# A change to a kernel

A Trainium2 kernel in raw Bass for eight cores. Each change is traced through the code before it is run; then its result is given, and at the end why.

## The inputs

From the reference program:

~~~python
kernel_name = 'mk_rec_standalone_d1_rec_r8_6b3016'
~~~

The reference program's inputs, by name, type and shape, before any split over the cores:

~~~text
r_x: float32 [512, 40, 64]
L0_rec_Wq0: float32 [128, 64]
L0_rec_Wk0: float32 [128, 64]
L0_rec_Wv0: float32 [128, 64]
L0_rec_Wr0: float32 [128, 64]
L0_rec_lnw0: float32 [128]
L0_rec_lnb0: float32 [128]
L0_rec_Wq1: float32 [128, 128]
L0_rec_Wk1: float32 [128, 128]
L0_rec_Wv1: float32 [128, 128]
L0_rec_Wr1: float32 [128, 128]
L0_rec_lnw1: float32 [128]
L0_rec_lnb1: float32 [128]
L0_rec_Wq2: float32 [128, 128]
L0_rec_Wk2: float32 [128, 128]
L0_rec_Wv2: float32 [128, 128]
L0_rec_Wr2: float32 [128, 128]
L0_rec_lnw2: float32 [128]
L0_rec_lnb2: float32 [128]
L0_rec_Wf: float32 [1, 5120]
L0_rec_bf: float32 [1]
~~~

## The kernel

This version passes the check below. Parts that the changes do not touch are left out, as marked.

~~~python
import concourse.bass as bass
from concourse import mybir
from contextlib import ExitStack
CORES = 8
B, F, E0, D, H, HD, LAYERS = 512, 40, 64, 128, 2, 64, 3
SAMPLES = B // CORES
Q, K, V, R = range(4)
SPT = 3
P = SPT * F
ROWS = -(-SAMPLES // SPT)
TILES = 4
STREAM_TILES = [3, 4, 4, 4, 4, 3]
STREAMS = len(STREAM_TILES)
STREAM_START = [sum(STREAM_TILES[:s]) for s in range(STREAMS)]
assert sum(STREAM_TILES) == ROWS and max(STREAM_TILES) == TILES
SPG = SPT * TILES
TOK = TILES * P
TH = TILES * H
UNITS = STREAMS * LAYERS
LAYER_WEIGHTS = {0: 1, 2: 2}
SCORES_WEIGHTS = {1: 1, 3: 2}
READ_OUT_SLOT = 3
WIDE = 128
PAD = P - F
X_BUFS, PAD_BUFS, NORM_BUFS = 4, 2, 4
EPS = 1e-5
W_SCALE = 64.0
P_SCALE = 64.0
S_SCALE = 1.0 / HD ** 0.5 / W_SCALE
def build(nc, x, w0_qk, w0_vr, w12, ln, read_out, out):
    f32 = mybir.dt.float32
    f16 = mybir.dt.float16
    ALU = mybir.AluOpType
    ACT = mybir.ActivationFunctionType
    AX = mybir.AxisListType
    ctx = ExitStack()
    with ctx:
        def sb(name, shape, dt=f32):
            return ctx.enter_context(nc.sbuf_tensor(name, shape, dt))
        def pb(name, banks=1):
            return ctx.enter_context(nc.psum_tensor(name, [128, banks * 512], f32))
        def sem(name):
            return ctx.enter_context(nc.semaphore(name))
        ident = sb("ident", [128, 128])
        centred = sb("centred", [128, 128])
        minus_ident = sb("minus_ident", [128, 128], f16)
        in_sample = sb("in_sample", [P, SPT])
        minus_half = sb("minus_half", [P, TILES])
        warm = sb("warm", [128, 1])
        zeros = sb("zeros", [128, 512], f16)
        w0_qk_in = sb("w0_qk_in", [D, 2, 2 * E0])
        w0_vr_in = sb("w0_vr_in", [2 * E0, 2 * D])
        w12_in = sb("w12_in", [D, LAYERS - 1, 4, D])
        ln_in = sb("ln_in", [D, 2, LAYERS - 1])
        affine = sb("affine", [D, LAYERS - 1, D])
        w_qk = sb("w_qk", [D, 2, D])
# ... lines 57 to 62 left out
        wf_sum = sb("wf_sum", [P, 1])
# ... lines 64 to 66 left out
        neg_bf = sb("neg_bf", [P, 1])
        x_t = sb("x_t", [2 * E0, ROWS * P])
        x0 = sb("x0", [2 * E0, STREAMS, TOK + WIDE - P], f16)
        x_hi = sb("x_hi", [D, X_BUFS, TOK + WIDE - P], f16)
        x_lo = sb("x_lo", [D, X_BUFS, TOK + WIDE - P], f16)
        q_hi = sb("q_hi", [D, PAD_BUFS, PAD + SPG * P], f16)
        q_lo = sb("q_lo", [D, PAD_BUFS, PAD + SPG * P], f16)
        y_hi = sb("y_hi", [D, H, TOK], f16)
        y_lo = sb("y_lo", [D, H, TOK], f16)
        v_hi = sb("v_hi", [P, 2, TILES, D], f16)
        v_lo = sb("v_lo", [P, 2, TILES, D], f16)
        smax = sb("smax", [P, TH])
        shifted = sb("shifted", [P, TH, F])
        expd = sb("expd", [P, 2, TH, F])
        ssum = sb("ssum", [P, TH])
        rsum = sb("rsum", [P, TH])
        rsum_own = sb("rsum_own", [P, 2, TH, SPT])
        probs = sb("probs", [P, TH, SPT, F])
        pt_hi = sb("pt_hi", [P, 2, TH, WIDE], f16)
        pt_lo = sb("pt_lo", [P, 2, TH, WIDE], f16)
        o_sb = sb("o_sb", [P, 2, TILES, D])
        stats = sb("stats", [P, 2, TILES, 6])
        mean_var = sb("mean_var", [P, NORM_BUFS, TILES, 2])
        var_eps = sb("var_eps", [P, 2, TILES])
        neg_mean = sb("neg_mean", [P, 2, TILES])
        rstd = sb("rstd", [P, NORM_BUFS, TILES])
        normed = sb("normed", [P, STREAMS, TILES, D])
        weighed = sb("weighed", [P, 2, TILES, D])
        dot_terms = sb("dot_terms", [P, 2, TILES, D])
        dots = sb("dots", [P, ROWS])
        centred_dots = sb("centred_dots", [P, ROWS])
        neg_z = sb("neg_z", [P, ROWS])
        e_y = sb("e_y", [ROWS, SPT])
        d_y = sb("d_y", [ROWS, SPT])
        y_out = sb("y_out", [ROWS, SPT])
        y_ps = pb("y_ps", H)
        vr_ps = pb("vr_ps", 2)
        pt_ps = pb("pt_ps", 2)
        s_ps, xt_ps = pb("s_ps"), pb("xt_ps")
        w_ps = xt_ps
        def a_view(l):
            if l == 0:
                return vr_ps[:].rearrange("p (h c) -> p h c", h=H)[:, :, 0:D]
            return w_ps[:, 0:H * D].rearrange("p (h d) -> p h d", h=H)
# ... lines 111 to 118 left out
        masks_built = sem("masks_built")
# ... lines 120 to 135 left out
        wf_ready = sem("wf_ready")
# ... lines 137 to 149 left out
        rsum_done = sem("rsum_done")
        rsum_own_done = sem("rsum_own_done")
        probs_done = [sem("probs_a_done"), sem("probs_b_done")]
        pt_ready = [sem("pta_ready"), sem("ptb_ready")]
        pt_hi_copied = [sem("pta_hi_copied"), sem("ptb_hi_copied")]
        pt_lo_copied = sem("pt_lo_copied")
        vr_ready = sem("vr_ready")
        v_hi_copied = sem("v_hi_copied")
        v_lo_copied = sem("v_lo_copied")
        o_ready = sem("o_ready")
        relu_done = sem("relu_done")
        stats_done = sem("stats_done")
        mean_var_done = sem("mean_var_done")
        var_eps_done = sem("var_eps_done")
        neg_mean_done = sem("neg_mean_done")
        rstd_done = sem("rstd_done")
        normed_done = sem("normed_done")
        weighed_done = sem("weighed_done")
        dots_done = sem("dots_done")
        dve_dots_done = sem("dve_dots_done")
        centred_done = sem("centred_done")
        z_done = sem("z_done")
        logits_ready = sem("logits_ready")
# ... lines 173 to 177 left out
        def layer(k):
            return k // STREAMS
        def stream(k):
            return k % STREAMS
        def exists(k):
            return 0 <= k < UNITS
        def last_layer(k):
            return layer(k) == LAYERS - 1
        def tiles(k):
            return STREAM_TILES[stream(k)]
        def over_slots(slot):
            for k in range(-1, UNITS + 2):
                slot(k)
        def pe_subtracts(k):
            return 1 < k < STREAMS
        def loaded_once(k):
            return k < 3
        def at_once(k):
            return layer(k) > 0 and k < UNITS - 1
        def first_inputs(k):
            return [n for n in (2 * k + 2, 2 * k + 3) if 0 <= n < STREAMS]
        def to_normalise(k):
            return [n for n in (k - 3, k - 2) if exists(n) and (n < UNITS - 2) == (n == k - 3)]
        def dve_dots(k):
            return tiles(k) if k == UNITS - 1 else 2
        def to_sum(k):
            return [n for n in (k - 4,) if k < UNITS and exists(n) and last_layer(n)]
        def to_centre(k):
            return [n for n in (k - 4,) if k < UNITS and exists(n) and last_layer(n)]
        def x_lo_wait(engine, k):
            if layer(k) == 0:
                engine.wait_ge(x0_lo_copied, k + 1)
            else:
                engine.wait_ge(x_lo_copied, k - STREAMS + 1)
        def x_of(buf, k):
            return buf[:, k % (STREAMS if layer(k) == 0 else X_BUFS), :]
        def x_columns(buf, k):
            return x_of(buf, k)[:, 0:tiles(k) * P]
        def x_tile(buf, k, t):
            return x_of(buf, k)[:, t * P:t * P + WIDE]
        def q_columns(buf, k):
            n = tiles(k) * SPT
            return buf[:, k % PAD_BUFS, PAD:PAD + n * P].rearrange("p (n w) -> p n w", w=P)[:, :, 0:F]
        def q_window(buf, k, n):
            at = PAD + n * P - n % SPT * F
            return buf[:, k % PAD_BUFS, at:at + WIDE]
        def by_sample(ap, n):
            return ap.rearrange("p (n f) -> p n f", n=n)
        def pt_view(k):
            nt = tiles(k)
            return pt_ps[0:P, :].rearrange("p (h c) -> p h c", h=2)[:, :, 0:nt * P].rearrange("p h (a f) -> p h a f", f=P)
        def vr_banks(k):
            return y_ps if k == UNITS - 1 else vr_ps
        def vr_view(n, k):
            nt = tiles(k)
            return vr_banks(k)[0:P, :].rearrange("p (t n d) -> p t n d", n=2, d=D)[:, 0:nt, n, :]
        x_loads = ((0, 1), (1, 2), (2, 3), (3, 4), (4, STREAMS))
        def x_part(k):
            return slice(0, E0) if loaded_once(k) else slice(0, 2 * E0)
        @block.sync
        def _(sp):
            def load_x(i):
                first, end = x_loads[i]
                stop = STREAM_START[end] if end < STREAMS else ROWS
                cols = slice(STREAM_START[first] * P, stop * P)
                sp.dma_start(x_t[x_part(first), cols], x[x_part(first), cols]).then_inc(x_loaded[i], 16)
            def load_w12(l):
                sp.dma_start(w12_in[:, l - 1, :, :].rearrange("p n d -> p (n d)"),
                             w12[:, (l - 1) * 4 * D:l * 4 * D]).then_inc(w12_loaded[l - 1], 16)
# ... lines 247 to 260 left out
        def _(pool):
            pool.memset(ident[:], 0.0).then_inc(masks_set, 1)
            pool.memset(in_sample[:], P_SCALE).then_inc(masks_set, 1)
            pool.memset(minus_half[:], -0.5).then_inc(masks_built, 1)
            pool.wait_ge(masks_set, 2)
            pool.affine_select(out=ident[:], in_=ident[:], compare_op=ALU.not_equal, fill=1.0, base=0,
                               pattern=[[-1, 128]], channel_multiplier=1).then_inc(masks_built, 1)
            pool.affine_select(out=in_sample[:], in_=in_sample[:], compare_op=ALU.is_ge, fill=0.0, base=0,
                               pattern=[[-F, SPT]], channel_multiplier=1).then_inc(masks_set, 1)
            pool.wait_ge(masks_set, 3)
            pool.affine_select(out=in_sample[:], in_=in_sample[:], compare_op=ALU.is_ge, fill=0.0, base=F - 1,
                               pattern=[[F, SPT]], channel_multiplier=-1).then_inc(masks_built, 1)
            pool.wait_ge(masks_built, 3)
            pool.affine_select(out=centred[:], in_=ident[:], compare_op=ALU.is_ge, fill=-1.0, base=D - 2,
                               pattern=[[0, 128]], channel_multiplier=-1).then_inc(masks_built, 1)
            pool.tensor_scalar(minus_ident[:], ident[:], -1.0, None, ALU.mult).then_inc(masks_built, 1)
            pool.memset(x_hi[:], 1.0).then_inc(x_hi_padded, 1)
            def copy_x0_lo(k):
                if k == 3:
                    pool.wait_ge(affine_built, 2 * (LAYERS - 1))
                if k == 4:
                    pool.wait_ge(probs_done[1], 1)
                pool.wait_ge(x0_lo_copied, k)
                pool.wait_ge(x_hi_copied, k + 1)
                at = STREAM_START[k] * P
                own = x_columns(x0, k)[E0:]
                pool.tensor_tensor(own, x_t[E0:, at:at + tiles(k) * P], own, ALU.subtract).then_inc(x0_lo_copied, 1)
                pool.wait_ge(x0_lo_copied, k + 1)
            def affine_matrices():
                pool.wait_ge(ln_loaded, 16)
                pool.wait_ge(masks_built, 4)
                for l in range(LAYERS - 1):
                    pool.tensor_scalar(affine[:, l, 0:D - 1], centred[:, 0:D - 1], ln_in[:, 0, l:l + 1], None, ALU.mult)\
                        .then_inc(affine_built, 1)
                    pool.tensor_copy(affine[:, l, D - 1:D], ln_in[:, 1, l:l + 1]).then_inc(affine_built, 1)
            def read_out_weights():
                pool.wait_ge(read_out_loaded, 16)
                wf, lnw, lnb = (read_out_in[:, n * D:(n + 1) * D] for n in range(3))
                pool.tensor_tensor(wf_scaled[:], wf, lnw, ALU.mult).then_inc(wf_step, 1)
                pool.tensor_tensor(wf_bias[:], wf, lnb, ALU.mult).then_inc(wf_step, 1)
                pool.wait_ge(wf_step, 2)
                pool.tensor_scalar(neg_wf_bias[:], wf_bias[:], -1.0, None, ALU.mult).then_inc(wf_step, 1)
                pool.tensor_scalar(neg_bf[:], read_out_in[:, 3 * D:], -1.0, None, ALU.mult).then_inc(wf_step, 1)
            def own_inverses(k):
                th = tiles(k) * H
                pool.wait_ge(rsum_done, k + 1)
                pool.tensor_tensor(rsum_own[:, k % 2, 0:th, :],
                                   rsum[:, 0:th].rearrange("p (a b) -> p a b", b=1).to_broadcast([P, th, SPT]),
                                   in_sample[:].rearrange("p (a b) -> p a b", a=1).to_broadcast([P, th, SPT]),
                                   ALU.mult).then_inc(rsum_own_done, 1)
            def normalise(k):
                nt = tiles(k)
# ... lines 313 to 341 left out
            def slot(k):
                one = k - 1
                if k == -1:
                    affine_matrices()
                if k < 1:
                    for n in first_inputs(k):
                        if not loaded_once(n):
                            copy_x0_lo(n)
                if exists(one):
                    own_inverses(one)
                    pool.wait_ge(rsum_own_done, one + 1)
                    normalise(one)
                if k == 1:
                    for n in first_inputs(k):
                        copy_x0_lo(n)
                if k == READ_OUT_SLOT:
                    read_out_weights()
                for n in to_normalise(k):
                    if last_layer(n) and dve_dots(n) < tiles(n):
                        weigh(n)
                    inverse_deviation(n)
                    if not last_layer(n):
                        apply_norm(n)
            over_slots(slot)
        @block.scalar
        def _(act):
# ... lines 368 to 371 left out
            def copy_x_hi(k):
                cols = tiles(k) * P
                if layer(k) == 0:
                    act.wait_ge(x_loaded[[i for i, (a, b) in enumerate(x_loads) if a <= k < b][0]], 16)
                    at = STREAM_START[k] * P
                    parts = x_part(k)
                    act.activation(x_columns(x0, k)[parts], x_t[parts, at:at + cols], ACT.Copy).then_inc(x_hi_copied, 1)
                else:
                    act.wait_ge(x_hi_padded, 1)
                    act.wait_ge(x_lo_padded, 1)
                    act.wait_ge(xt_ready, k - STREAMS + 1)
                    act.activation(x_columns(x_hi, k)[0:D - 1], xt_ps[0:D - 1, 0:cols], ACT.Copy).then_inc(x_hi_copied, 1)
            def spread(k):
# ... lines 385 to 391 left out
                for buf, q in ((x0, q_hi),) if layer(k) == 0 else ((x_hi, q_hi), (x_lo, q_lo)):
                    ins = act.activation(q_columns(q, k), by_sample(x_columns(buf, k), tiles(k) * SPT), ACT.Copy)
                ins.then_inc(q_done, 1)
            def a_high(l):
                act.wait_ge(a_ready, H * (l + 1))
                act.activation(a_hi[:, l, :, :], a_view(l), ACT.Copy, scale=W_SCALE).then_inc(a_hi_done, 1)
            def vr_weights_high(l):
                source = w0_vr_in[:] if l == 0 else w_ps[:, 2 * D:4 * D]
                if l == 0:
                    act.wait_ge(w0_loaded[1], 16)
                else:
                    act.wait_ge(layer_weights_ready, l)
                act.activation(vr_hi[:, l, :], source, ACT.Copy, scale=W_SCALE).then_inc(vr_hi_done, 1)
            def copy_qk(l):
                act.wait_ge(layer_weights_ready, l)
                act.activation(w_qk[:].rearrange("p n d -> p (n d)"), w_ps[:, 0:2 * D], ACT.Copy).then_inc(qk_copied, 1)
            def copy_y_hi(k, h):
                cols = tiles(k) * P
                act.wait_ge(y_ready, H * k + h + 1)
                if exists(k - 1):
                    act.wait_ge(scores_ready, k)
                act.activation(y_hi[:, h, 0:cols], y_ps[:, h * 512:h * 512 + cols], ACT.Copy).then_inc(y_hi_copied, 1)
            def copy_y0_lo(k):
                cols = tiles(k) * P
                act.wait_ge(y_low_ready, sum(pe_subtracts(n) for n in range(k + 1)))
                act.activation(y_lo[:, 0, 0:cols], y_ps[:, 0:cols], ACT.Copy).then_inc(y_lo_copied, 1)
            def exp(k):
                th = tiles(k) * H
                act.wait_ge(shift_done, k + 1)
                if exists(k - 2):
                    for done in probs_done:
                        act.wait_ge(done, k - 1)
                act.activation(expd[:, k % 2, 0:th, :], shifted[:, 0:th, :], ACT.Exp, scale=S_SCALE).then_inc(exp_done, 1)
            def copy_v_hi(k):
                act.wait_ge(vr_ready, k + 1)
                act.activation(v_hi[:, k % 2, 0:tiles(k), :], vr_view(0, k), ACT.Copy, scale=1.0 / P_SCALE)\
                    .then_inc(v_hi_copied, 1)
            def copy_pt_hi(k, half):
                nt = tiles(k)
                act.wait_ge(pt_ready[half], k + 1)
                if k == 0:
                    act.wait_ge(pt_padded, 2)
                act.activation(pt_hi[:, k % 2, half * nt:(half + 1) * nt, 0:P],
                               pt_view(k)[:, half, :, :], ACT.Copy)\
                    .then_inc(pt_hi_copied[half], 1)
            def relu(k, half):
                nt = tiles(k)
                of = slice(0, 2) if half == 0 else slice(2, nt)
                act.wait_ge(o_ready, 2 * k + half + 1)
                if exists(k - 2) and half == 0:
                    if last_layer(k - 2):
                        act.wait_ge(weighed_done, stream(k - 2) + 1)
                        act.wait_ge(dve_dots_done, stream(k - 2) + 1)
                    else:
                        act.wait_ge(normed_done, k - 1)
                act.activation(o_sb[:, k % 2, of, :], vr_view(1, k)[:, of, :], ACT.Relu).then_inc(relu_done, 1)
            def norm_terms(k):
                nt = tiles(k)
                act.wait_ge(mean_var_done, k + 1)
                if exists(k - 2):
                    act.wait_ge(rstd_done, k - 1)
                act.activation(var_eps[:, k % 2, 0:nt], mean_var[:, k % NORM_BUFS, 0:nt, 1], ACT.Copy, bias=EPS * W_SCALE ** 2)\
                    .then_inc(var_eps_done, 1)
                if not last_layer(k):
                    if exists(k - 2):
                        act.wait_ge(normed_done, k - 1)
                    act.activation(neg_mean[:, k % 2, 0:nt], mean_var[:, k % NORM_BUFS, 0:nt, 0], ACT.Copy, scale=-1.0).then_inc(neg_mean_done, 1)
            def sum_weighed(k):
                act.wait_ge(weighed_done, stream(k) + 1)
                for t in range(dve_dots(k), tiles(k)):
                    row = STREAM_START[stream(k)] + t
                    ins = act.activation(weighed[:, k % 2, t, :], weighed[:, k % 2, t, :], ACT.Copy,
                                         accum_out=dots[:, row:row + 1])
                ins.then_inc(dots_done, 1)
            def slot(k):
                now, after, one, two = k, k + 1, k - 1, k - 2
                if k == -1:
                    copy_x_hi(0)
                    a_high(0)
                    spread(0)
                if exists(two) and k < UNITS:
                    copy_v_hi(two)
                if k - 1 in SCORES_WEIGHTS:
                    a_high(SCORES_WEIGHTS[k - 1])
                for n in to_sum(k):
                    sum_weighed(n)
                if k == 0:
                    vr_weights_high(0)
                if k - 1 in LAYER_WEIGHTS:
                    copy_qk(LAYER_WEIGHTS[k - 1])
                    vr_weights_high(LAYER_WEIGHTS[k - 1])
                if exists(after) and after > 0:
                    spread(after)
                if exists(after):
                    copy_y_hi(after, 0)
                    copy_y_hi(after, 1)
                if k == -1:
                    copy_x_hi(1)
                if k == 0:
                    copy_x_hi(2)
                if k < UNITS:
                    for n in to_normalise(k):
                        norm_terms(n)
                if exists(now):
                    exp(now)
                if k == 0:
                    copy_x_hi(3)
                if k == 1:
                    copy_x_hi(4)
                    copy_x_hi(5)
# ... lines 502 to 507 left out
                if exists(after) and pe_subtracts(after):
                    copy_y0_lo(after)
                if exists(k + 2) and layer(k + 2) > 0:
                    copy_x_hi(k + 2)
                if exists(one) and k < UNITS:
                    copy_pt_hi(one, 0)
                    copy_pt_hi(one, 1)
                if k == UNITS - 1:
                    copy_v_hi(one)
                    sum_weighed(k - 3)
                    copy_v_hi(now)
                if k == UNITS:
                    sum_weighed(k - 3)
                    norm_terms(k - 3)
                    relu(one, 0)
                    relu(one, 1)
                    norm_terms(two)
                if k == UNITS + 1:
                    sum_weighed(k - 3)
                    norm_terms(two)
            over_slots(slot)
            act.wait_ge(logits_ready, 1)
            act.wait_ge(wf_step, 4)
            act.activation(e_y[:], s_ps[0:ROWS, 0:SPT], ACT.Exp, scale=1.0 / P_SCALE, bias=neg_bf[0:ROWS, :]).then_inc(y_exp, 1)
        @block.vector
        def _(dve):
            dve.memset(warm[:], 0.0).then_inc(warm_set, 1)
            dve.memset(zeros[:], 0.0).then_inc(zeros_set, 1)
            for s in range(STREAMS):
                dve.memset(x0[:, s, STREAM_TILES[s] * P:STREAM_TILES[s] * P + WIDE - P], 0.0).then_inc(x0_padded, 1)
            for part in (pt_hi, pt_lo):
                dve.memset(part[:, :, :, P:], 0.0).then_inc(pt_padded, 1)
            dve.memset(q_hi[:], 0.0).then_inc(q_hi_zeroed, 1)
            dve.memset(x_lo[:], 0.0).then_inc(x_lo_padded, 1)
            def zero_q_lo(n):
                dve.memset(q_lo[:, n, :], 0.0).then_inc(q_lo_zeroed, 1)
            def copy_x0_lo(k):
                at = STREAM_START[k] * P
                dve.wait_ge(x_hi_copied, k + 1)
                hi, lo = x_columns(x0, k)[0:E0], x_columns(x0, k)[E0:]
                dve.tensor_tensor(lo, x_t[0:E0, at:at + tiles(k) * P], hi, ALU.subtract).then_inc(x0_lo_copied, 1)
            def copy_x_lo(k):
                cols = tiles(k) * P
                dve.wait_ge(x_hi_copied, k + 1)
                dve.tensor_tensor(x_columns(x_lo, k)[0:D - 1], xt_ps[0:D - 1, 0:cols],
                                  x_columns(x_hi, k)[0:D - 1], ALU.subtract).then_inc(x_lo_copied, 1)
            def a_low(l):
                dve.wait_ge(a_hi_done, l + 1)
                dve.scalar_tensor_tensor(a_lo[:, l, :, :], a_view(l), W_SCALE, a_hi[:, l, :, :], ALU.mult, ALU.subtract)\
                    .then_inc(a_lo_done, 1)
            def vr_weights_low(l):
                source = w0_vr_in[:] if l == 0 else w_ps[:, 2 * D:4 * D]
                dve.wait_ge(vr_hi_done, l + 1)
                dve.scalar_tensor_tensor(vr_lo[:, l, :], source, W_SCALE, vr_hi[:, l, :], ALU.mult, ALU.subtract)\
                    .then_inc(vr_lo_done, 1)
            def copy_y_lo(k, first, end):
                cols = tiles(k) * P
                dve.wait_ge(y_hi_copied, H * k + end)
                dve.tensor_tensor(y_lo[:, first:end, 0:cols],
                                  y_ps[:].rearrange("p (h c) -> p h c", h=H)[:, first:end, 0:cols],
                                  y_hi[:, first:end, 0:cols], ALU.subtract).then_inc(y_lo_copied, end - first)
            def maxima(k):
                th = tiles(k) * H
# ... lines 571 to 573 left out
            def shift(k):
# ... lines 575 to 577 left out
                dve.tensor_tensor(shifted[:, 0:th, :], scores,
                                  smax[:, 0:th].rearrange("p (a b) -> p a b", b=1).to_broadcast([P, th, F]),
                                  ALU.subtract).then_inc(shift_done, 1)
            def sum_exps(k):
                th = tiles(k) * H
                dve.wait_ge(exp_done, k + 1)
                dve.tensor_reduce(ssum[:, 0:th], expd[:, k % 2, 0:th, :], AX.X, ALU.add).then_inc(sum_done, 1)
            def invert_sums(k):
                th = tiles(k) * H
                dve.wait_ge(sum_done, k + 1)
                if exists(k - 1):
                    dve.wait_ge(rsum_own_done, k)
                dve.reciprocal(rsum[:, 0:th], ssum[:, 0:th]).then_inc(rsum_done, 1)
            def copy_v_lo(k):
                nt = tiles(k)
                dve.wait_ge(v_hi_copied, k + 1)
                dve.scalar_tensor_tensor(v_lo[:, k % 2, 0:nt, :], vr_view(0, k), 1.0 / P_SCALE, v_hi[:, k % 2, 0:nt, :],
                                         ALU.mult, ALU.subtract).then_inc(v_lo_copied, 1)
            def copy_pt_lo(k, first, end):
                nt = tiles(k)
                lo, hi = (part[:, k % 2, 0:2 * nt, 0:P].rearrange("p (h a) f -> p h a f", h=2)[:, first:end, :, :]
                          for part in (pt_lo, pt_hi))
                for half in range(first, end):
                    dve.wait_ge(pt_hi_copied[half], k + 1)
                dve.tensor_tensor(lo, pt_view(k)[:, first:end, :, :], hi, ALU.subtract).then_inc(pt_lo_copied, end - first)
            def statistics(k):
                nt = tiles(k)
                for t in range(nt):
                    dve.wait_ge(relu_done, 2 * k + t // 2 + 1)
                    ins = dve.bn_stats(stats[:, k % 2, t, :], o_sb[:, k % 2, t, :])
                ins.then_inc(stats_done, 1)
            def sum_dots(k):
                dve.wait_ge(wf_step, 4)
                for t in range(dve_dots(k)):
                    row = STREAM_START[stream(k)] + t
                    ins = dve.scalar_tensor_tensor(dot_terms[:, k % 2, t, :], o_sb[:, k % 2, t, :], 1.0, wf_scaled[:],
                                                   ALU.mult, ALU.mult, accum_out=dots[:, row:row + 1])
                ins.then_inc(dve_dots_done, 1)
            def moments(k):
                nt = tiles(k)
                dve.wait_ge(stats_done, k + 1)
                if exists(k - NORM_BUFS) and not last_layer(k - NORM_BUFS):
                    dve.wait_ge(normed_done, k - NORM_BUFS + 1)
                for t in range(nt):
                    ins = dve.bn_aggr(mean_var[:, k % NORM_BUFS, t, :], stats[:, k % 2, t, :])
                ins.then_inc(mean_var_done, 1)
            def read_out_sums():
                dve.wait_ge(wf_step, 4)
                dve.tensor_reduce(wf_sum[:], wf_scaled[:], AX.X, ALU.add).then_inc(wf_ready, 1)
                dve.tensor_reduce(neg_wfb_sum[:], neg_wf_bias[:], AX.X, ALU.add).then_inc(wf_ready, 1)
            def rows_of(k):
                first = STREAM_START[stream(k)]
                return slice(first, first + tiles(k))
            def centre_dots(k):
                nt, s, rows = tiles(k), stream(k), rows_of(k)
                dve.wait_ge(mean_var_done, k + 1)
                dve.wait_ge(dve_dots_done, s + 1)
                if dve_dots(k) < nt:
                    dve.wait_ge(dots_done, s + 1)
                dve.wait_ge(wf_ready, 2)
                dve.scalar_tensor_tensor(centred_dots[:, rows], mean_var[:, k % NORM_BUFS, 0:nt, 0], wf_sum[:], dots[:, rows],
                                         ALU.mult, ALU.subtract).then_inc(centred_done, 1)
            def scale_dots(k):
                nt, s, rows = tiles(k), stream(k), rows_of(k)
                dve.wait_ge(centred_done, s + 1)
                dve.wait_ge(rstd_done, k + 1)
                dve.tensor_tensor(neg_z[:, rows], centred_dots[:, rows], rstd[:, k % NORM_BUFS, 0:nt], ALU.mult).then_inc(z_done, 1)
            def slot(k):
                now, after, one, two = k, k + 1, k - 1, k - 2
                if k == -1:
                    copy_x0_lo(0)
                    a_low(0)
                if exists(two) and k < UNITS:
                    copy_v_lo(two)
                if k - 1 in LAYER_WEIGHTS:
                    vr_weights_low(LAYER_WEIGHTS[k - 1])
                if k - 1 in SCORES_WEIGHTS:
# ... lines 655 to 674 left out
                if k in (1, 2):
                    zero_q_lo(k - 1)
                if exists(now):
                    sum_exps(now)
                if now == UNITS - 1:
                    invert_sums(now)
                if k == UNITS:
                    copy_pt_lo(one, 0, 1)
                    copy_pt_lo(one, 1, 2)
                    moments(k - 3)
                    sum_dots(k - 3)
                if exists(two):
                    statistics(two)
                if k == UNITS:
                    moments(two)
                if exists(two) and last_layer(two) and k < UNITS - 1:
                    sum_dots(two)
                if exists(now) and exists(after):
                    invert_sums(now)
                if exists(k + 2) and layer(k + 2) > 0:
                    copy_x_lo(k + 2)
                if exists(one) and k < UNITS:
                    if at_once(one):
                        copy_pt_lo(one, 0, 2)
                    else:
                        copy_pt_lo(one, 0, 1)
                        copy_pt_lo(one, 1, 2)
                if k == UNITS - 1:
                    copy_v_lo(one)
                    copy_v_lo(now)
                if k == UNITS + 1:
                    centre_dots(k - 5)
                    centre_dots(k - 4)
                    moments(two)
                    scale_dots(k - 5)
                    scale_dots(k - 4)
                    sum_dots(k - 3)
                    sum_dots(two)
                    centre_dots(k - 3)
                    centre_dots(two)
                    scale_dots(k - 3)
                    scale_dots(two)
            over_slots(slot)
            dve.wait_ge(y_exp, 1)
            dve.tensor_scalar(d_y[:], e_y[:], 1.0, None, ALU.add).then_inc(head_step, 1)
            dve.wait_ge(head_step, 1)
            dve.reciprocal(y_out[:], d_y[:]).then_inc(out_ready, 1)
        @block.tensor
        def _(pe):
            def warm_up(products):
                pe.wait_ge(zeros_set, 1)
                for _ in range(products):
                    pe.matmul(pt_ps[:, 0:512], zeros[:, 0:128], zeros[:], start=True, stop=True)
# ... lines 728 to 733 left out
            def affine_weights(l):
                pe.wait_ge(w12_loaded[l - 1], 16)
                pe.wait_ge(affine_built, 2 * l)
                pe.wait_ge(a_lo_done, l)
                w = w12_in[:, l - 1, :, :]
                for n in (Q, K):
                    pe.matmul(w_ps[:, n * D:(n + 1) * D], w[:, n, :], affine[:, l - 1, :], start=True, stop=True)
                pe.matmul(w_ps[:, 2 * D:4 * D], affine[:, l - 1, :], w[:, V:R + 1, :].rearrange("p n d -> p (n d)"),
                          start=True, stop=True).then_inc(layer_weights_ready, 1)
            def scores_weights(l):
                pe.wait_ge(qk_copied, l)
# ... lines 745 to 758 left out
            def project_keys(k):
                cols = tiles(k) * P
                l = layer(k)
                if k == 0:
                    pe.wait_ge(a_hi_done, 1)
                elif k % STREAMS == 0:
                    pe.wait_ge(a_lo_done, l + 1)
                pe.wait_ge(x_hi_copied, k + 1)
                x_lo_wait(pe, k)
                if k == 0:
                    for h in range(H):
                        pe.matmul(y_ps[:, h * 512:h * 512 + cols], a_hi[:, l, h, :], x_columns(x0, k), start=True, stop=False)
                    pe.wait_ge(a_lo_done, 1)
                    for h in range(H):
                        pe.matmul(y_ps[:, h * 512:h * 512 + cols], a_lo[:, l, h, :], x_columns(x0, k),
                                  start=False, stop=True).then_inc(y_ready, 1)
                    return
                for h in range(H):
                    if l == 0:
                        parts = ((a_hi[:, l, h, :], x_columns(x0, k)), (a_lo[:, l, h, :], x_columns(x0, k)))
                    else:
                        hi, lo = a_hi[:, l, h, :], a_lo[:, l, h, :]
                        parts = ((hi, x_columns(x_hi, k)), (lo, x_columns(x_hi, k)), (hi, x_columns(x_lo, k)))
                    for m, (a, xs) in enumerate(parts):
                        ins = pe.matmul(y_ps[:, h * 512:h * 512 + cols], a, xs, start=(m == 0), stop=(m == len(parts) - 1))
                    ins.then_inc(y_ready, 1)
            def subtract_y_high(k, h):
                cols = tiles(k) * P
                if k == 2:
                    pe.wait_ge(masks_built, 5)
                pe.wait_ge(y_hi_copied, H * k + h + 1)
                pe.matmul(y_ps[:, h * 512:h * 512 + cols], minus_ident[:], y_hi[:, h, 0:cols], start=False, stop=True,
                          skip_group_check=True).then_inc(y_low_ready, 1)
            def project_values(k):
                l = layer(k)
                if k % STREAMS == 0:
                    pe.wait_ge(vr_lo_done, l + 1)
                if k == 0:
                    pe.wait_ge(x0_padded, STREAMS)
                for t in range(tiles(k)):
                    if k == UNITS - 1 and t == 0:
                        pe.wait_ge(y_lo_copied, H * UNITS)
                    elif exists(k - 1) and t % 2 == 0 and k < UNITS - 1:
                        pe.wait_ge(relu_done, 2 * (k - 1) + t // 2 + 1)
                    if l == 0:
                        xs = x_tile(x0, k, t)
                        parts = ((xs, vr_hi[:, l, :]), (xs, vr_lo[:, l, :]))
                    else:
                        hi, lo = x_tile(x_hi, k, t), x_tile(x_lo, k, t)
                        parts = ((hi, vr_hi[:, l, :]), (hi, vr_lo[:, l, :]), (lo, vr_hi[:, l, :]))
                    for m, (xs, w) in enumerate(parts):
                        ins = pe.matmul(vr_banks(k)[:, t * 2 * D:(t + 1) * 2 * D], xs, w, start=(t % 2 == 0 and m == 0),
                                        stop=(m == len(parts) - 1), skip_group_check=True)
                ins.then_inc(vr_ready, 1)
            def scores(k):
                pe.wait_ge(y_hi_copied, H * (k + 1))
                pe.wait_ge(y_lo_copied, H * (k + 1))
                pe.wait_ge(q_done, k + 1)
                if exists(k - 1):
                    pe.wait_ge(shift_done, k)
                for t in range(tiles(k)):
                    for s in range(SPT):
                        n = t * SPT + s
                        hi, lo = (y[:, :, n * F:(n + 1) * F] for y in (y_hi, y_lo))
                        if layer(k) == 0:
                            xs = q_window(q_hi, k, n)
                            parts = ((xs, hi), (xs, lo))
                        else:
                            x_h, x_l = q_window(q_hi, k, n), q_window(q_lo, k, n)
                            parts = ((x_h, hi), (x_h, lo), (x_l, hi))
                        for m, (xs, y) in enumerate(parts):
                            ins = pe.matmul(s_ps[:, t * H * F:(t + 1) * H * F], xs, y,
                                            start=(s == 0 and m == 0), stop=(s == SPT - 1 and m == len(parts) - 1))
                ins.then_inc(scores_ready, 1)
            def transpose_probs(k):
                nt = tiles(k)
                if k == 0:
                    pe.wait_ge(masks_built, 4)
                for half in range(2):
                    pe.wait_ge(probs_done[half], k + 1)
                    if exists(k - 1):
                        pe.wait_ge(pt_lo_copied, 2 * k)
                    for a in range(nt):
                        ins = pe.transpose(pt_view(k)[:, half, a, :],
                                           probs[:, half * TILES + a, :, :].rearrange("p s f -> p (s f)"), ident[0:P, 0:P])
                    ins.then_inc(pt_ready[half], 1)
            def attend(k):
                nt = tiles(k)
                pe.wait_ge(v_hi_copied, k + 1)
                pe.wait_ge(v_lo_copied, k + 1)
                for a in range(2 * nt):
                    if a % nt == 0:
                        pe.wait_ge(pt_hi_copied[a // nt], k + 1)
                        pe.wait_ge(pt_lo_copied, 2 * k + (2 if at_once(k) else a // nt + 1))
                    t, h = a // H, a % H
                    d = slice(h * HD, (h + 1) * HD)
                    at = t * 2 * D + D + h * HD
                    for p, v in ((pt_hi, v_hi), (pt_hi, v_lo), (pt_lo, v_hi)):
                        ins = pe.matmul(vr_banks(k)[:, at:at + HD], p[:, k % 2, a, :], v[:, k % 2, t, d], start=False, stop=True, skip_group_check=True)
                    if a in (2 * H - 1, 2 * nt - 1):
                        ins.then_inc(o_ready, 1)
            def slot(k):
                now, after, one, two = k, k + 1, k - 1, k - 2
                if k == -1:
                    warm_up(3)
                    first_scores_weights()
                    warm_up(2)
                if exists(now):
                    scores(now)
                if exists(after):
                    project_keys(after)
                if k == -1:
                    warm_up(3)
                if exists(two) and k != UNITS:
                    attend(two)
                if exists(after) and pe_subtracts(after):
                    subtract_y_high(after, 0)
                if k + 2 >= STREAMS and exists(k + 2):
                    transpose_input(k + 2)
                if exists(one):
                    transpose_probs(one)
                if k == UNITS:
                    attend(two)
                if exists(one) and one != UNITS - 1:
                    project_values(one)
                if k == UNITS - 1:
                    project_values(now)
                if k in LAYER_WEIGHTS:
                    affine_weights(LAYER_WEIGHTS[k])
                if k in SCORES_WEIGHTS:
                    scores_weights(SCORES_WEIGHTS[k])
            over_slots(slot)
            pe.wait_ge(wf_ready, 2)
            to = s_ps[0:ROWS, 0:SPT]
            pe.matmul(to, neg_wfb_sum[:].to_broadcast([P, ROWS]), in_sample[:], start=True, stop=False)
            pe.wait_ge(z_done, STREAMS)
            pe.matmul(to, neg_z[:], in_sample[:], start=False, stop=True).then_inc(logits_ready, 1)
_PRE = "L0_rec_"
def kernel(**inputs):
    import numpy as _np
    import concourse.bacc as _bacc
    from concourse import mybir as _mybir
    from concourse.bass_utils import run_bass_kernel_spmd as _run
    def of(name, l):
        return _np.asarray(inputs[f"{_PRE}{name}{l}"])
    starts = [SPT * r for r in range(ROWS - 1)] + [SAMPLES - SPT]
    samples = _np.concatenate([_np.arange(r, r + SPT) for r in starts])
    x = _np.asarray(inputs["r_x"]).reshape(CORES, SAMPLES, F, E0)[:, samples]
    x = x.reshape(CORES, ROWS * P, E0).transpose(0, 2, 1)
    last = LAYERS - 1
    wf = _np.asarray(inputs[_PRE + "Wf"]).reshape(F, D)
    rows = [_np.broadcast_to(a, (P, a.shape[-1])) for a in (of("lnw", last), of("lnb", last), _np.asarray(inputs[_PRE + "bf"]))]
    shared = {
        "w0_qk": _np.concatenate([of(n, 0) for n in ("Wq", "Wq", "Wk", "Wk")], axis=1),
        "w0_vr": _np.concatenate([_np.concatenate([of(n, 0).T for n in ("Wv", "Wr")], axis=1)] * 2, axis=0),
        "w12": _np.concatenate([of(n, l).T for l in range(1, LAYERS) for n in ("Wq", "Wk", "Wv", "Wr")], axis=1),
        "ln": _np.stack([of(n, l) for n in ("lnw", "lnb") for l in range(last)], axis=1),
        "read_out": _np.concatenate([_np.concatenate([wf] * SPT, axis=0)] + rows, axis=1),
    }
    per_core = [{"x": _np.concatenate([x[c]] * 2, axis=0), **shared} for c in range(CORES)]
    per_core = [{"in_" + n: _np.ascontiguousarray(a) for n, a in arrays.items()} for arrays in per_core]
    nc = _bacc.Bacc("TRN2", target_bir_lowering=False, num_devices=CORES)
    args = [nc.dram_tensor(n, a.shape, _mybir.dt.from_np(a.dtype), kind="ExternalInput").ap() for n, a in per_core[0].items()]
    out = nc.dram_tensor("out_y", (ROWS, SPT), _mybir.dt.float32, kind="ExternalOutput").ap()
    build(nc, *args, out)
    r = _run(nc, per_core, core_ids=list(range(CORES)))
    kept = SPT * (ROWS - 1)
    y = [_np.concatenate([core["out_y"][:-1].reshape(kept, 1), core["out_y"][-1, kept - SAMPLES:].reshape(-1, 1)])
         for core in r.results]
    return _np.concatenate(y, axis=0)
~~~

## The check

Each version is built for the chip and then run in the instruction-level simulator with its race detector on. The run must end, and the outputs must be finite and agree with the reference within bounds. A version can fail by a data race, a semaphore race, a deadlock, NaN or inf, wrong values, a read of memory that it has not written, or a refusal by the build. The simulator fills memory that was never written with NaN and refuses most reads of bytes that still belong to an earlier tile.

## Change 1, to the kernel above

~~~diff
--- before.py
+++ after.py
@@ -44,6 +44,7 @@
         ident = sb("ident", [128, 128])
         centred = sb("centred", [128, 128])
         minus_ident = sb("minus_ident", [128, 128], f16)
+        minus_scaled = sb("minus_scaled", [P, 128], f16)
         in_sample = sb("in_sample", [P, SPT])
         minus_half = sb("minus_half", [P, TILES])
         warm = sb("warm", [128, 1])
@@ -93,9 +94,9 @@
         normed = sb("normed", [P, STREAMS, TILES, D])
         weighed = sb("weighed", [P, 2, TILES, D])
         dot_terms = sb("dot_terms", [P, 2, TILES, D])
-        dots = sb("dots", [P, ROWS])
-        centred_dots = sb("centred_dots", [P, ROWS])
-        neg_z = sb("neg_z", [P, ROWS])
+        dots = sb("dots", [P, ROWS + 1])
+        centred_dots = sb("centred_dots", [P, ROWS + 1])
+        neg_z = sb("neg_z", [P, ROWS + 1])
         e_y = sb("e_y", [ROWS, SPT])
         d_y = sb("d_y", [ROWS, SPT])
         y_out = sb("y_out", [ROWS, SPT])
@@ -156,6 +157,9 @@
         vr_ready = sem("vr_ready")
         v_hi_copied = sem("v_hi_copied")
         v_lo_copied = sem("v_lo_copied")
+        v_low_ready = sem("v_low_ready")
+        end_v_lo_copied = sem("end_v_lo_copied")
+        dots_padded = sem("dots_padded")
         o_ready = sem("o_ready")
         relu_done = sem("relu_done")
         stats_done = sem("stats_done")
@@ -274,6 +278,7 @@
             pool.affine_select(out=centred[:], in_=ident[:], compare_op=ALU.is_ge, fill=-1.0, base=D - 2,
                                pattern=[[0, 128]], channel_multiplier=-1).then_inc(masks_built, 1)
             pool.tensor_scalar(minus_ident[:], ident[:], -1.0, None, ALU.mult).then_inc(masks_built, 1)
+            pool.tensor_scalar(minus_scaled[:], ident[0:P, :], -P_SCALE, None, ALU.mult).then_inc(masks_built, 1)
             pool.memset(x_hi[:], 1.0).then_inc(x_hi_padded, 1)
             def copy_x0_lo(k):
                 if k == 3:
@@ -423,9 +428,13 @@
                         act.wait_ge(done, k - 1)
                 act.activation(expd[:, k % 2, 0:th, :], shifted[:, 0:th, :], ACT.Exp, scale=S_SCALE).then_inc(exp_done, 1)
             def copy_v_hi(k):
-                act.wait_ge(vr_ready, k + 1)
+                act.wait_ge(vr_ready, {UNITS - 2: UNITS, UNITS - 1: UNITS - 1}.get(k, k + 1))
                 act.activation(v_hi[:, k % 2, 0:tiles(k), :], vr_view(0, k), ACT.Copy, scale=1.0 / P_SCALE)\
                     .then_inc(v_hi_copied, 1)
+            def copy_end_v_lo(k):
+                act.wait_ge(v_low_ready, UNITS - k)
+                act.activation(v_lo[:, k % 2, 0:tiles(k), :], vr_view(0, k), ACT.Copy, scale=1.0 / P_SCALE)\
+                    .then_inc(end_v_lo_copied, 1)
             def copy_pt_hi(k, half):
                 nt = tiles(k)
                 act.wait_ge(pt_ready[half], k + 1)
@@ -475,6 +484,8 @@
                     a_high(SCORES_WEIGHTS[k - 1])
                 for n in to_sum(k):
                     sum_weighed(n)
+                if k == UNITS - 1:
+                    copy_v_hi(now)
                 if k == 0:
                     vr_weights_high(0)
                 if k - 1 in LAYER_WEIGHTS:
@@ -489,6 +500,8 @@
                     copy_x_hi(1)
                 if k == 0:
                     copy_x_hi(2)
+                if k == UNITS - 1:
+                    copy_end_v_lo(now)
                 if k < UNITS:
                     for n in to_normalise(k):
                         norm_terms(n)
@@ -514,11 +527,11 @@
                     copy_pt_hi(one, 1)
                 if k == UNITS - 1:
                     copy_v_hi(one)
+                    copy_end_v_lo(one)
                     sum_weighed(k - 3)
-                    copy_v_hi(now)
+                    norm_terms(two)
                 if k == UNITS:
                     sum_weighed(k - 3)
-                    norm_terms(k - 3)
                     relu(one, 0)
                     relu(one, 1)
                     norm_terms(two)
@@ -538,6 +551,7 @@
             for part in (pt_hi, pt_lo):
                 dve.memset(part[:, :, :, P:], 0.0).then_inc(pt_padded, 1)
             dve.memset(q_hi[:], 0.0).then_inc(q_hi_zeroed, 1)
+            dve.memset(dots[:, ROWS:], 0.0).then_inc(dots_padded, 1)
             dve.memset(x_lo[:], 0.0).then_inc(x_lo_padded, 1)
             def zero_q_lo(n):
                 dve.memset(q_lo[:, n, :], 0.0).then_inc(q_lo_zeroed, 1)
@@ -642,6 +656,23 @@
                 dve.wait_ge(centred_done, s + 1)
                 dve.wait_ge(rstd_done, k + 1)
                 dve.tensor_tensor(neg_z[:, rows], centred_dots[:, rows], rstd[:, k % NORM_BUFS, 0:nt], ALU.mult).then_inc(z_done, 1)
+            def pair_of(k, ap):
+                first = STREAM_START[stream(k)]
+                return ap[:, first:first + 2 * TILES].rearrange("p (n t) -> p n t", n=2)
+            def centre_pair(k):
+                at, s = k % NORM_BUFS, stream(k)
+                dve.wait_ge(mean_var_done, k + 2)
+                dve.wait_ge(dve_dots_done, s + 2)
+                dve.wait_ge(dots_done, min(s + 2, STREAMS - 1))
+                dve.wait_ge(wf_ready, 2)
+                dve.wait_ge(dots_padded, 1)
+                dve.scalar_tensor_tensor(pair_of(k, centred_dots), mean_var[:, at:at + 2, :, 0], wf_sum[:], pair_of(k, dots),
+                                         ALU.mult, ALU.subtract).then_inc(centred_done, 2)
+            def scale_pair(k):
+                at, s = k % NORM_BUFS, stream(k)
+                dve.wait_ge(centred_done, s + 2)
+                dve.wait_ge(rstd_done, k + 2)
+                dve.tensor_tensor(pair_of(k, neg_z), pair_of(k, centred_dots), rstd[:, at:at + 2, :], ALU.mult).then_inc(z_done, 2)
             def slot(k):
                 now, after, one, two = k, k + 1, k - 1, k - 2
                 if k == -1:
@@ -681,8 +712,6 @@
                 if k == UNITS:
                     copy_pt_lo(one, 0, 1)
                     copy_pt_lo(one, 1, 2)
-                    moments(k - 3)
-                    sum_dots(k - 3)
                 if exists(two):
                     statistics(two)
                 if k == UNITS:
@@ -700,20 +729,16 @@
                         copy_pt_lo(one, 0, 1)
                         copy_pt_lo(one, 1, 2)
                 if k == UNITS - 1:
-                    copy_v_lo(one)
-                    copy_v_lo(now)
+                    moments(two)
+                    sum_dots(two)
                 if k == UNITS + 1:
-                    centre_dots(k - 5)
-                    centre_dots(k - 4)
                     moments(two)
-                    scale_dots(k - 5)
-                    scale_dots(k - 4)
                     sum_dots(k - 3)
                     sum_dots(two)
-                    centre_dots(k - 3)
-                    centre_dots(two)
-                    scale_dots(k - 3)
-                    scale_dots(two)
+                    centre_pair(k - 5)
+                    scale_pair(k - 5)
+                    centre_pair(k - 3)
+                    scale_pair(k - 3)
             over_slots(slot)
             dve.wait_ge(y_exp, 1)
             dve.tensor_scalar(d_y[:], e_y[:], 1.0, None, ALU.add).then_inc(head_step, 1)
@@ -810,6 +835,15 @@
                         ins = pe.matmul(vr_banks(k)[:, t * 2 * D:(t + 1) * 2 * D], xs, w, start=(t % 2 == 0 and m == 0),
                                         stop=(m == len(parts) - 1), skip_group_check=True)
                 ins.then_inc(vr_ready, 1)
+            def subtract_v_high(k):
+                nt = tiles(k)
+                pe.wait_ge(masks_built, 6)
+                pe.wait_ge(v_hi_copied, {UNITS - 2: UNITS, UNITS - 1: UNITS - 1}[k])
+                for t in range(0, nt, 2):
+                    end = min(t + 2, nt)
+                    to = vr_banks(k)[:].rearrange("p (t n d) -> p t n d", n=2, d=D)[:, t:end, 0, :]
+                    ins = pe.matmul(to, minus_scaled[:], v_hi[:, k % 2, t:end, :], start=False, stop=True, skip_group_check=True)
+                ins.then_inc(v_low_ready, 1)
             def scores(k):
                 pe.wait_ge(y_hi_copied, H * (k + 1))
                 pe.wait_ge(y_lo_copied, H * (k + 1))
@@ -844,8 +878,11 @@
                     ins.then_inc(pt_ready[half], 1)
             def attend(k):
                 nt = tiles(k)
-                pe.wait_ge(v_hi_copied, k + 1)
-                pe.wait_ge(v_lo_copied, k + 1)
+                if k < UNITS - 2:
+                    pe.wait_ge(v_hi_copied, k + 1)
+                    pe.wait_ge(v_lo_copied, k + 1)
+                else:
+                    pe.wait_ge(end_v_lo_copied, UNITS - k)
                 for a in range(2 * nt):
                     if a % nt == 0:
                         pe.wait_ge(pt_hi_copied[a // nt], k + 1)
@@ -869,8 +906,12 @@
                     project_keys(after)
                 if k == -1:
                     warm_up(3)
+                if k == UNITS - 1:
+                    project_values(now)
                 if exists(two) and k != UNITS:
                     attend(two)
+                if k == UNITS - 1:
+                    subtract_v_high(now)
                 if exists(after) and pe_subtracts(after):
                     subtract_y_high(after, 0)
                 if k + 2 >= STREAMS and exists(k + 2):
@@ -882,7 +923,7 @@
                 if exists(one) and one != UNITS - 1:
                     project_values(one)
                 if k == UNITS - 1:
-                    project_values(now)
+                    subtract_v_high(one)
                 if k in LAYER_WEIGHTS:
                     affine_weights(LAYER_WEIGHTS[k])
                 if k in SCORES_WEIGHTS:
@@ -892,7 +933,7 @@
             to = s_ps[0:ROWS, 0:SPT]
             pe.matmul(to, neg_wfb_sum[:].to_broadcast([P, ROWS]), in_sample[:], start=True, stop=False)
             pe.wait_ge(z_done, STREAMS)
-            pe.matmul(to, neg_z[:], in_sample[:], start=False, stop=True).then_inc(logits_ready, 1)
+            pe.matmul(to, neg_z[:, 0:ROWS], in_sample[:], start=False, stop=True).then_inc(logits_ready, 1)
 _PRE = "L0_rec_"
 def kernel(**inputs):
     import numpy as _np
~~~

### Trace

1. The diff, hunk by hunk.
   - New SBUF tensor `minus_scaled` [P,128] f16. `dots`, `centred_dots` and `neg_z` grow to ROWS+1 columns.
   - New semaphores `v_low_ready`, `end_v_lo_copied`, `dots_padded`.
   - Pool: writes `minus_scaled` and raises `masks_built` to 6.
   - Act: `copy_v_hi` gets swapped `vr_ready` thresholds for units 16 and 17; new `copy_end_v_lo` writes `v_lo`. In slot 17, `copy_v_hi(17)` and `copy_end_v_lo(17)` come early and `copy_v_hi(16)`, `copy_end_v_lo(16)` late; `norm_terms(15)` moves from slot 18 to slot 17.
   - DVE: memset of `dots[:, ROWS:]`; `centre_pair`/`scale_pair` replace eight calls; `moments(15)` and `sum_dots(15)` move to slot 17; `copy_v_lo(16)` and `copy_v_lo(17)` go.
   - PE: new `subtract_v_high`; `attend` waits on `end_v_lo_copied` for 16 and 17; in slot 17 `project_values(17)` moves ahead of `attend(15)`; the last matmul slices `neg_z`.

2. Constants. UNITS = 18, STREAMS = 6, ROWS = 22, P = 120. Stream starts are 0, 3, 7, 11, 15, 19. Units 12 to 17 are the last layer; unit 17 has 3 tiles, unit 16 has 4.

3. `minus_scaled`. `masks_built` counts minus_half, ident, in_sample (3), centred (4), minus_ident (5), minus_scaled (6), and `pe.wait_ge(masks_built, 6)` covers the new write. As stationary operand it has K = 120 and M = 128; the moving `v_hi[:, k % 2, t:end, :]` has 120 partitions and up to 256 columns, inside one bank. Columns 120 to 127 are zero off the diagonal, so those output rows gain 0. Both operands are f16 in SBUF. Legal.

4. PSUM bits for the subtraction. `project_values` starts each bank with `start=(t % 2 == 0 and m == 0)` and writes 2*D columns per tile, setting the bits. `subtract_v_high` uses `start=False`, so it adds -64 * v_hi onto V. `copy_end_v_lo` then divides by 64, giving the residual. Values close. For unit 17 the target is `y_ps`, guarded by `pe.wait_ge(y_lo_copied, H * UNITS)` = 36, so the keys there have been read.

5. Counts of `vr_ready`. Units 0 to 15 give 16. PE slot 17 issues `project_values(17)` first (17), then `project_values(16)` (18). The map `{UNITS - 2: UNITS, UNITS - 1: UNITS - 1}` gives 18 for unit 16 and 17 for unit 17. `v_hi_copied` similarly reaches 17 with unit 17 and 18 with unit 16, which `subtract_v_high` uses. Consistent.

6. Deadlock in slot 17? PE: scores(17), project 17, attend 15, subtract 17, transpose_probs 16, project 16, subtract 16. Act: copy_v_hi 15, sum_weighed 13, copy_v_hi 17, copy_end_v_lo 17, norm_terms 14, exp 17, the left-out lines, copy_pt_hi 16, copy_v_hi 16, copy_end_v_lo 16, sum_weighed 14, norm_terms 15. `copy_end_v_lo(17)` waits `v_low_ready` 1, from PE after attend(15), which needs v_hi and v_lo of 15, both issued earlier than any wait on it. `project_values(16)` waits `relu_done` 31 and 32; relu(15) needs attend(15), already past. No cycle appears in the printed lines.

7. Slot reuse of `v_hi`. The buffer is `[P, 2, TILES, D]`, indexed `k % 2`; units 15 and 17 share slot 1. When may `copy_v_hi(17)` overwrite unit 15's values? In the old order PE ran attend(15) before project_values(17), so `vr_ready` 18 implied that attend(15) had completed, since the Trainium skill's TensorE page says matmuls start and complete in program order. The new order puts
   `if k == UNITS - 1: project_values(now)` above `if exists(two) and k != UNITS: attend(two)`.
   The 17th `vr_ready` therefore fires before attend(15) reads `v[:, k % 2, t, d]` from `v_hi` slot 1.

8. Does any other wait hold `copy_v_hi(17)` back? On Act its only wait is `act.wait_ge(vr_ready, 17)`. Earlier in that slot stand `copy_v_hi(15)`, waiting on `vr_ready` 16, and `sum_weighed(13)`, waiting on `weighed_done` 2; neither follows attend(15). The Act instruction that would follow it is relu(15), which waits on `o_ready`; it cannot stand earlier in printed code, and the left-out lines of the slot come after `exp(now)`, below `copy_v_hi(17)`. Slot 16 cannot contain a wait on attend(15), which PE issues only in slot 17. project_values(17) itself waits on `y_lo_copied` 36, which is upstream of attend(15). So Act's write to `v_hi[:, 1, 0:3, :]` and PE's reads of the same bytes in attend(15) are unordered.

9. A second reader is also exposed: DVE's `copy_v_lo(15)` reads `v_hi[:, 1]`, and `copy_v_hi(17)` has no wait on `v_lo_copied` 16. The PE wait for it sits in attend(15), after the increment that frees Act. The write of `v_lo` slot 1 by `copy_end_v_lo(17)`, by contrast, waits on `v_low_ready`, which lies behind attend(15); that one closes. Unit 16's slot 0 was last read by attend(14) in slot 16, before `vr_ready` 18; closed too.

10. `centre_pair(14)`: mean_var slots 2 and 3, rows 7 to 14, waits 16, 4, 4. `centre_pair(16)`: slots 0 and 1, rows 15 to 22. Tile 3 of slot 1 is left by unit 13's four-tile `moments`, so it is written; `dots` column 22 is memset to 0, and the final matmul takes `neg_z[:, 0:ROWS]`. The matching `rstd` column rests on `inverse_deviation`, left out. `dots_done` reaches 5 by sum_weighed of 12 to 16, matching `min(s + 2, STREAMS - 1)`. If the left-out calls centre 12 and 13 through `to_centre`, `centred_done` and `z_done` reach 6.

11. `moments(15)` in slot 17 follows `statistics(15)`, overwriting mean_var slot 3 after `normed_done` 12. `norm_terms(15)` waits `mean_var_done` 16. `sum_dots(15)` gives the fourth `dve_dots_done`. These close.

12. Weighing: the arithmetic, thresholds and pair views hold. The fault is steps 7 to 9: the moved projection releases `copy_v_hi(17)` into a buffer slot that attend(15) has still to read, immediately next on PE. It is unordered on every schedule. Wrong values could follow, but the race is met first. The forecast is a data race on `v_hi` slot 1.

Verdict before the run: it fails with a data race (chance of passing: 5 in 100).

### Result

The version failed with a data race.

~~~text
RaceCondition: Single-core race (core 0)
WRITE(v_hi) without proper synchronization with prior op READ(v_hi) which is DVE instruction #290, but this WRITE is only synchronized with DVE instructions through #280.
Prior Instruction I-1544 : DVE TensorScalarPtr wait:S[v_hi_copied]>=16 out=[dt.float16@v_lo_set+512:[[1024, 120], [1, 512]]] in=[dt.float32@vr_ps_set:[[1024, 120], [256, 4], [1, 128]], 0.015625, dt.float16@v_hi_set+512:[[1024, 120], [1, 512]]] op0=AluOpType.mult reverse0=False op1=AluOpType.subtract reverse1=False apply_transpose=False is_tensor_scalar_addr=False is_scalar_tensor_tensor=True is_tensor_tensor_scan=False negate_second_output=False  update:S[v_lo_copied]++1
Current Instruction I-918 : ACT Activation wait:S[vr_ready]>=17 out=[dt.float16@v_hi_set+512:[[1024, 120], [1, 384]]] in=[dt.float32@y_ps_set:[[1024, 120], [256, 3], [1, 128]], 0, 0.015625, 0] func=ActivationFunctionType.Copy  update:S[v_hi_copied]++1
~~~

## Trying a fix

Step 9 found the reported pair: I-1544 is DVE `copy_v_lo(15)`, the waiting read, and I-918 is Act `copy_v_hi(17)`, released by `vr_ready` 17. Step 7's reader is the same slot's other one. A wait for `o_ready` 32, the end of `attend(15)`, covers both.

~~~diff
--- before.py
+++ after.py
@@ -486,4 +486,5 @@
                     sum_weighed(n)
                 if k == UNITS - 1:
+                    act.wait_ge(o_ready, 2 * one)
                     copy_v_hi(now)
                 if k == 0:
~~~

Two `o_ready` counts per unit make 32 after `attend(15)`, which itself waits for `v_lo_copied` 16, so both readers of `v_hi` slot 1 precede the write. The new risk is a cycle: `attend(15)` needs `copy_v_hi(15)`, earlier on Act in this slot, and the probability copies of slot 16, so none appears. What remains is a second fault in the left-out `inverse_deviation`, `weigh` or relu lines, or in the padded pair views; that is a modest risk. Chance of passing: 85 in 100.

The patched version passed the check.

The run confirms that the wait ends the race and that no second fault shows in the simulator; the patched version was not run on a chip. The patch cures the fault: `2 * one` is 32, and both readers of `v_hi` slot 1 now precede the write. It gives up the overlap of `copy_v_hi(17)` with `attend(15)`. Issuing `project_values(now)` after `attend(two)` again would order them too, but would take back that move.

## Why change 1 failed

The rule that decides the case is that a wait orders a write only after what precedes the increment it counts. Before change 1, `project_values(17)` came after `attend(15)` and its waits, so the increment that released Act stood behind both readers.

The rule comes from the code and message. The Trainium skill's overview calls unsynchronised engine access a real hazard, so a chip could read unit 17's values as unit 15's; not run.

The trace in hindsight. The forecast of a data race on `v_hi` slot 1 was right. Steps 7 to 9 decided it, and they hold; step 9 named the pair reported. Steps 7 and 8 put PE's `attend(15)` forward as the first reader; that pair is real by the code, but the message does not name it. Steps 6 and 10 lean on left-out lines and say so. The patched version keeps the swapped thresholds, the PE subtraction and the pair views, so its pass supports steps 3 to 6, 10 and 11 in the simulator.

To carry over. When a producer's work is issued earlier on one engine, recheck every buffer slot its semaphore releases: each reader of the unit that shares the slot, on every engine, must still come before the write that the increment releases, by that increment or by another wait or an explicit drain.
